# A change to a kernel

A Trainium2 kernel in Tile for eight cores. Each change is traced through the code before it is run; then its result is given, and at the end why.

## The inputs

From the reference program:

~~~python
kernel_name = 'mk_adj_preln_d2_adj_256_6af9d3'
~~~

The reference program's inputs, by name, type and shape, before any split over the cores:

~~~text
x: bfloat16 [128, 128, 256]
adj: bfloat16 [128, 128, 128]
L0_gnn_weight: bfloat16 [256, 256]
L0_gnn_bias: bfloat16 [256]
L1_gnn_fc_w: bfloat16 [256, 2048]
L1_gnn_fc_b: bfloat16 [2048]
L1_gnn_q_w: bfloat16 [256, 1]
L1_gnn_q_b: bfloat16 [1]
L1_gnn_k_w: bfloat16 [256, 1]
L1_gnn_k_b: bfloat16 [1]
L1_gnn_fp_w: bfloat16 [2048, 256]
L1_gnn_fp_b: bfloat16 [256]
~~~

## The kernel

This version passes the check below. Lines that stand in the diff are not repeated here, as marked.

~~~python
import numpy as np
import concourse.bass as bass
import concourse.tile as tile
from concourse import mybir
from concourse.masks import make_identity
ACT = mybir.ActivationFunctionType
OP = mybir.AluOpType
AX = mybir.AxisListType
F32 = mybir.dt.float32
BF = mybir.dt.bfloat16
P = 128
NG = 16
GS = 4
H = 8
D = 256
SHIFT = 39.6
ALL8 = ("core_a", "core_b", "hbm")
def input_shard_spec():
    return {
        "x": (ALL8, None, None),
        "adj": (ALL8, None, None),
        "L1_gnn_fc_w": (None, ALL8),
        "L1_gnn_fc_b": (ALL8,),
        "L1_gnn_fp_w": (ALL8, None),
    }
def kernel(tc, ins, outs):
# ... lines 27 to 33 stand in the diff
        tc.tile_pool(name="io", bufs=1) as io,
# ... lines 35 to 311 stand in the diff
~~~

## The check

Each version is built for the chip and then run in the instruction-level simulator with its race detector on. The run must end, and the outputs must be finite and agree with the reference within bounds. A version can fail by a data race, a semaphore race, a deadlock, NaN or inf, wrong values, a read of memory that it has not written, or a refusal by the build. The simulator fills memory that was never written with NaN and refuses most reads of bytes that still belong to an earlier tile. Tile gives a tile its slot at its first write; tiles of one tag take their slots in the order in which the code first writes them, while other ready work may be reordered; a deadlock over slots is found when the kernel is built.

## Change 1, to the kernel above

~~~diff
--- before.py
+++ after.py
@@ -27,7 +27,8 @@
     nc = tc.nc
     x, adj, out = ins["x"], ins["adj"], outs[0]
     groups = [list(range(8))]
-    MC = D + 2
+    MQ = D + 2
+    MC = D + 4
     PS = bass.MemoryType.PSUM
     with (
         tc.tile_pool(name="const", bufs=1) as cp,
@@ -35,277 +36,421 @@
         tc.tile_pool(name="work", bufs=2) as wk,
         tc.tile_pool(name="dram", bufs=2, space=bass.MemoryType.DRAM) as dp,
         tc.tile_pool(name="ps", bufs=1, space=PS) as ps,
+        tc.manual_schedule(),
     ):
+        NW = NG // GS
+        xv = x.rearrange("g n d -> n g d")
+        av = adj.rearrange("g n m -> n g m")
+        ov = out.rearrange("(r g) n d -> n r g d", r=8)
+        xs = [io.tile([P, GS, D], BF, name=f"x{G}") for G in range(NW)]
+        ads = [io.tile([P, GS, P], BF, name=f"a{G}") for G in range(NW)]
+        fcw = cp.tile([P, 2, D], BF, name="fcw")
+        fpx = cp.tile([P, 2, MQ], BF, name="fpx")
+        fcb = cp.tile([P, 2], BF, name="fcb")
+        w0 = cp.tile([P, 2, D], BF, name="w0")
+        b0 = cp.tile([P, D], BF, name="b0")
+        fpbc = cp.tile([P, 2], BF, name="fpbc")
+        qkb = cp.tile([P, 2], BF, name="qkb")
+        nc.sync.dma_start(out=fcw[:], in_=ins["L1_gnn_fc_w"].rearrange("(c p) d -> p c d", p=P))
+        nc.scalar.dma_start(out=fpx[:, :, D:D + 1], in_=ins["L1_gnn_q_w"].rearrange("(c p) d -> p c d", p=P))
+        nc.sync.dma_start(out=fpx[:, :, 0:D], in_=ins["L1_gnn_fp_w"].rearrange("(c p) d -> p c d", p=P))
+        nc.scalar.dma_start(out=fpx[:, :, D + 1:D + 2], in_=ins["L1_gnn_k_w"].rearrange("(c p) d -> p c d", p=P))
+        nc.sync.dma_start(out=xs[0][:], in_=xv[:, 0:GS, :])
+        nc.scalar.dma_start(out=fcb[:], in_=ins["L1_gnn_fc_b"].rearrange("(c p) -> p c", p=P))
+        nc.sync.dma_start(out=ads[0][:], in_=av[:, 0:GS, :])
+        nc.sync.dma_start(out=w0[:], in_=ins["L0_gnn_weight"].rearrange("(c p) d -> p c d", p=P))
+        nc.sync.dma_start(out=b0[:], in_=ins["L0_gnn_bias"][:].unsqueeze(0).to_broadcast([P, D]))
+        nc.sync.dma_start(out=xs[1][:], in_=xv[:, GS:2 * GS, :])
+        nc.sync.dma_start(out=ads[1][:], in_=av[:, GS:2 * GS, :])
+        nc.sync.dma_start(out=fpbc[:], in_=ins["L1_gnn_fp_b"].rearrange("(c p) -> p c", p=P))
+        nc.sync.dma_start(out=qkb[:, 0:1], in_=ins["L1_gnn_q_b"][:].unsqueeze(0).to_broadcast([P, 1]))
+        nc.sync.dma_start(out=qkb[:, 1:2], in_=ins["L1_gnn_k_b"][:].unsqueeze(0).to_broadcast([P, 1]))
+        def loads_late():
+            for G in range(2, NW):
+                nc.sync.dma_start(out=xs[G][:], in_=xv[:, G * GS:(G + 1) * GS, :])
+                nc.sync.dma_start(out=ads[G][:], in_=av[:, G * GS:(G + 1) * GS, :])
         ident = cp.tile([P, P], BF, name="ident")
         make_identity(nc, ident[:])
         maskg = cp.tile([P, GS, P], BF, name="maskg")
         maskh = cp.tile([P, H, P], BF, name="maskh")
         mg = cp.tile([P, GS], F32, name="mg")
         mh = cp.tile([P, H], F32, name="mh")
-        nc.vector.reduce_sum(out=mg[:], in_=ident[:, 0:GS * H].rearrange("p (g h) -> p g h", h=H), axis=AX.X)
-        nc.vector.reduce_sum(out=mh[:], in_=ident[:, 0:GS * H].rearrange("p (g h) -> p h g", h=H), axis=AX.X)
-        nc.vector.tensor_copy(maskg[:], mg[:].unsqueeze(2).to_broadcast([P, GS, P]))
-        nc.vector.tensor_copy(maskh[:], mh[:].unsqueeze(2).to_broadcast([P, H, P]))
-        xs, ads = [], []
-        xv = x.rearrange("g n d -> n g d")
-        av = adj.rearrange("g n m -> n g m")
-        for G in range(NG // GS):
-            xt = io.tile([P, GS, D], BF, name=f"x{G}")
-            at = io.tile([P, GS, P], BF, name=f"a{G}")
-            xs.append(xt)
-            ads.append(at)
-        fcw = cp.tile([P, 2, D], BF, name="fcw")
-        fpx = cp.tile([P, 2, MC], BF, name="fpx")
-        fcb = cp.tile([P, 2], BF, name="fcb")
-        w0 = cp.tile([P, 2, D], BF, name="w0")
-        b0 = cp.tile([P, D], BF, name="b0")
-        fpb = cp.tile([P, D], BF, name="fpb")
-        qkb = cp.tile([P, 2], BF, name="qkb")
-        nc.sync.dma_start(out=fcw[:], in_=ins["L1_gnn_fc_w"].rearrange("(c p) d -> p c d", p=P))
-        nc.sync.dma_start(out=xs[0][:], in_=xv[:, 0:GS, :])
-        nc.scalar.dma_start(out=fpx[:, :, 0:D], in_=ins["L1_gnn_fp_w"].rearrange("(c p) d -> p c d", p=P))
-        nc.scalar.dma_start(out=ads[0][:], in_=av[:, 0:GS, :])
-        nc.gpsimd.dma_start(out=fpx[:, :, D:D + 1], in_=ins["L1_gnn_q_w"].rearrange("(c p) d -> p c d", p=P))
-        nc.gpsimd.dma_start(out=fpx[:, :, D + 1:D + 2], in_=ins["L1_gnn_k_w"].rearrange("(c p) d -> p c d", p=P))
-        nc.gpsimd.dma_start(out=fcb[:], in_=ins["L1_gnn_fc_b"].rearrange("(c p) -> p c", p=P))
-        nc.scalar.dma_start(out=w0[:], in_=ins["L0_gnn_weight"].rearrange("(c p) d -> p c d", p=P))
-        nc.sync.dma_start(out=b0[:], in_=ins["L0_gnn_bias"][:].unsqueeze(0).to_broadcast([P, D]))
-        nc.sync.dma_start(out=fpb[:], in_=ins["L1_gnn_fp_b"][:].unsqueeze(0).to_broadcast([P, D]))
-        nc.gpsimd.dma_start(out=qkb[:, 0:1], in_=ins["L1_gnn_q_b"][:].unsqueeze(0).to_broadcast([P, 1]))
-        nc.gpsimd.dma_start(out=qkb[:, 1:2], in_=ins["L1_gnn_k_b"][:].unsqueeze(0).to_broadcast([P, 1]))
-        for G in range(1, NG // GS):
-            nc.sync.dma_start(out=xs[G][:], in_=xv[:, G * GS:(G + 1) * GS, :])
-            nc.sync.dma_start(out=ads[G][:], in_=av[:, G * GS:(G + 1) * GS, :])
-        nhalf = cp.tile([P, NG], F32, name="nhalf")
-        nc.gpsimd.memset(nhalf[:], -0.5)
         b0h = cp.tile([P, D], BF, name="b0h")
-        nc.vector.tensor_scalar(out=b0h[:], in0=b0[:], scalar1=0.5, scalar2=None, op0=OP.add)
+        fks = [cp.tile([P, 2, P], BF, name=f"fk{i}") for i in range(2)]
+        rsns = [cp.tile([P, P], BF, name=f"rsn{i}") for i in range(2)]
+        for i in range(2):
+            nc.gpsimd.memset(fks[i][:], 0.0)
+            nc.gpsimd.memset(rsns[i][:], 0.0)
+        def consts():
+            nc.vector.reduce_sum(out=mg[:], in_=ident[:, 0:GS * H].rearrange("p (g h) -> p g h", h=H), axis=AX.X)
+            nc.vector.reduce_sum(out=mh[:], in_=ident[:, 0:GS * H].rearrange("p (g h) -> p h g", h=H), axis=AX.X)
+            nc.vector.tensor_copy(maskg[:], mg[:].unsqueeze(2).to_broadcast([P, GS, P]))
+            nc.vector.tensor_copy(maskh[:], mh[:].unsqueeze(2).to_broadcast([P, H, P]))
         fct = cp.tile([P, 2, D], BF, name="fct")
-        ptw = ps.tile([P, 2, D], BF, name="ptw", tag="tp")
-        for dc in range(2):
-            for ic in range(2):
-                nc.tensor.transpose(ptw[:, dc, ic * P:(ic + 1) * P], fcw[:, ic, dc * P:(dc + 1) * P], ident[:])
-        nc.vector.tensor_copy(fct[:], ptw[:])
         fcbb = cp.tile([P, 2, P], BF, name="fcbb")
-        nc.vector.tensor_copy(fcbb[:], fcb[:].unsqueeze(2).to_broadcast([P, 2, P]))
-        msg = cp.tile([P, 3, MC], BF, name="msg")
-        for s in range(3):
-            pm = ps.tile([P, MC], F32, name="pm", tag="v", bufs=2)
+        msg = cp.tile([P, 2, MC], BF, name="msg")
+        mall = cp.tile([P, 8, 2, MC], BF, name="mall")
+        cb = cp.tile([P, D], F32, name="cb")
+        bqk = cp.tile([P, H, 2], F32, name="bqk")
+        def fold():
+            ptw = ps.tile([P, 2, D], BF, name="ptw", tag="tp")
             for dc in range(2):
-                lt = fct[:, dc, s * P:(s + 1) * P] if s < 2 else fcbb[:, dc, :]
-                nc.tensor.matmul(pm[:], lt, fpx[:, dc, :], start=dc == 0, stop=dc == 1)
-            nc.scalar.activation(msg[:, s, :], pm[:], ACT.Copy)
-        mall = cp.tile([P, 8, 3, MC], BF, name="mall")
-        with tc.collective(replica_groups=groups, shared_outs=[mall[:]], sems=1) as cc:
-            (recv,) = cc.sems
-            inc = cc.remote_dma_broadcast_einops(
-                mall[:].rearrange("p r s c -> p r (s c)"), msg[:].rearrange("p s c -> p (s c)"),
-                remote_sem=recv, repeat="R p f -> S p R f")
-            cc.wait_inc(recv, inc, acquire=[mall[:]])
-        cb = cp.tile([P, D], F32, name="cb")
-        nc.vector.reduce_sum(out=cb[:], in_=mall[:, :, 2, 0:D].rearrange("p h o -> p o h"), axis=AX.X)
-        nc.vector.tensor_tensor(out=cb[:], in0=cb[:], in1=fpb[:], op=OP.add)
-        bqk = cp.tile([P, H, 2], F32, name="bqk")
-        nc.vector.tensor_tensor(
-            out=bqk[:], in0=mall[:, :, 2, D:MC], in1=qkb[:].unsqueeze(1).to_broadcast([P, H, 2]), op=OP.add)
-        st = {}
-        def l0(G):
+                for ic in range(2):
+                    nc.tensor.transpose(ptw[:, dc, ic * P:(ic + 1) * P], fcw[:, ic, dc * P:(dc + 1) * P], ident[:])
+            nc.scalar.activation(fct[:], ptw[:], ACT.Copy)
+            nc.scalar.activation(fcbb[:], fcb[:].unsqueeze(2).to_broadcast([P, 2, P]), ACT.Copy)
+            for s in range(2):
+                pm = ps.tile([P, MC], F32, name="pm", tag="v", bufs=2)
+                for dc in range(2):
+                    nc.tensor.matmul(
+                        pm[:, 0:MQ], fct[:, dc, s * P:(s + 1) * P], fpx[:, dc, :], start=dc == 0, stop=dc == 1)
+                for dc in range(2):
+                    nc.tensor.matmul(
+                        pm[:, MQ:MQ + 1], fpx[:, dc, s * P:(s + 1) * P], fcb[:, dc:dc + 1],
+                        start=dc == 0, stop=dc == 1)
+                for dc in range(2):
+                    nc.tensor.matmul(
+                        pm[:, MQ + 1:MC], fcbb[:, dc, :], fpx[:, dc, D + s:D + s + 1],
+                        start=dc == 0, stop=dc == 1)
+                nc.scalar.activation(msg[:, s, :], pm[:], ACT.Copy)
+            with tc.collective(replica_groups=groups, shared_outs=[mall[:]], sems=1) as cc:
+                (recv,) = cc.sems
+                inc = cc.remote_dma_broadcast_einops(
+                    mall[:].rearrange("p r s c -> p r (s c)"), msg[:].rearrange("p s c -> p (s c)"),
+                    remote_sem=recv, repeat="R p f -> S p R f")
+                cc.wait_inc(recv, inc, acquire=[mall[:]])
+        def bias_qk():
+            nc.vector.tensor_tensor(
+                out=bqk[:], in0=mall[:, :, :, MC - 1], in1=qkb[:].unsqueeze(1).to_broadcast([P, H, 2]), op=OP.add)
+        def bias_row():
+            cbc = cp.tile([P, 2], F32, name="cbc")
+            nc.vector.reduce_sum(out=cbc[:], in_=mall[:, :, :, MQ].rearrange("p h c -> p c h"), axis=AX.X)
+            nc.vector.tensor_tensor(out=cbc[:], in0=cbc[:], in1=fpbc[:], op=OP.add)
+            cbb = cp.tile([P, 2, P], BF, name="cbb")
+            nc.vector.tensor_copy(cbb[:], cbc[:].unsqueeze(2).to_broadcast([P, 2, P]))
+            pcb = ps.tile([P, D], F32, name="pcb", tag="sm")
+            for oc in range(2):
+                nc.tensor.matmul(pcb[:, oc * P:(oc + 1) * P], cbb[:, oc, :], ident[:], start=True, stop=True)
+            nc.vector.tensor_copy(cb[:], pcb[:])
+        st = [dict() for _ in range(NW)]
+        def a_stats(G):
+            s = st[G]
             xg, ag = xs[G], ads[G]
-            s = st[G] = {}
             bn = wk.tile([P, GS, 6], F32, name="bn1")
             mv = wk.tile([P, GS, 2], F32, name="mv1")
+            rs1 = s["rs1"] = wk.tile([P, GS], F32, name="rs1")
+            r1 = s["r1"] = wk.tile([P, GS, D], BF, name="r1")
+            amax = s["amax"] = wk.tile([P, GS], F32, name="amax", bufs=3)
             for g in range(GS):
                 nc.vector.bn_stats(bn[:, g, :], xg[:, g, :])
                 nc.vector.bn_aggr(mv[:, g, :], bn[:, g, :])
-            rs1 = wk.tile([P, GS], F32, name="rs1")
-            nc.gpsimd.tensor_scalar(out=rs1[:], in0=mv[:, :, 1], scalar1=1e-5, scalar2=None, op0=OP.add)
-            nc.gpsimd.tensor_tensor(out=rs1[:], in0=rs1[:], in1=nhalf[:, 0:GS], op=OP.pow)
-            r1 = wk.tile([P, GS, D], BF, name="r1")
-            for g in range(GS):
                 nc.vector.tensor_scalar(
                     out=r1[:, g, :], in0=xg[:, g, :], scalar1=mv[:, g, 0:1], scalar2=0.0,
                     op0=OP.subtract, op1=OP.max)
-            amax = wk.tile([P, GS], F32, name="amax", bufs=3)
+            nc.vector.tensor_scalar(
+                out=rs1[:], in0=mv[:, :, 1], scalar1=1e-5, scalar2=-0.5, op0=OP.add, op1=OP.pow)
             nc.vector.reduce_max(out=amax[:], in_=ag[:], axis=AX.X)
-            dd = wk.tile([P, GS, P], F32, name="dd")
+        def a_prep(G):
+            s = st[G]
+            dd = wk.tile([P, GS, P], F32, name="dd", bufs=1)
             nc.gpsimd.tensor_tensor(
-                out=dd[:], in0=ag[:], in1=amax[:].unsqueeze(2).to_broadcast([P, GS, P]), op=OP.subtract)
-            ab = wk.tile([P, GS, P], BF, name="ab")
+                out=dd[:], in0=ads[G][:], in1=s["amax"][:].unsqueeze(2).to_broadcast([P, GS, P]), op=OP.subtract)
+            is1 = s["is1"] = wk.tile([P, GS], F32, name="is1", bufs=3)
+            gt1 = s["gt1"] = wk.tile([P, GS], F32, name="gt1", bufs=3)
+            nc.gpsimd.tensor_scalar(out=is1[:], in0=s["amax"][:], scalar1=1.0, scalar2=None, op0=OP.is_equal)
+            nc.gpsimd.tensor_scalar(
+                out=gt1[:], in0=s["amax"][:], scalar1=1.0, scalar2=float(np.exp(SHIFT)), op0=OP.is_gt, op1=OP.mult)
+            xb = s["xb"] = wk.tile([P, GS, D], BF, name="xb")
+            nc.gpsimd.tensor_tensor(
+                out=xb[:], in0=xs[G][:], in1=b0h[:].unsqueeze(1).to_broadcast([P, GS, D]), op=OP.add)
+            ab = s["ab"] = wk.tile([P, GS, P], BF, name="ab")
             nc.scalar.activation(ab[:], dd[:], ACT.Exp, scale=1e7)
-            pt = ps.tile([P, 2, GS, P], BF, name="pt", tag="tp")
-            for g in range(GS):
-                nc.tensor.transpose(pt[:, 0, g, :], ag[:, g, :], ident[:])
-            for g in range(GS):
-                nc.tensor.transpose(pt[:, 1, g, :], ab[:, g, :], ident[:])
-            adjt = wk.tile([P, GS, P], BF, name="adjt")
-            nc.vector.tensor_tensor(
-                out=adjt[:], in0=pt[:, 0], in1=rs1[:].unsqueeze(2).to_broadcast([P, GS, P]), op=OP.mult)
-            abt = wk.tile([P, GS, P], BF, name="abt", bufs=3)
-            nc.scalar.activation(abt[:], pt[:, 1], ACT.Copy)
-            is1 = wk.tile([P, GS], F32, name="is1", bufs=3)
-            gt1 = wk.tile([P, GS], F32, name="gt1", bufs=3)
-            nc.gpsimd.tensor_scalar(out=is1[:], in0=amax[:], scalar1=1.0, scalar2=None, op0=OP.is_equal)
-            nc.gpsimd.tensor_scalar(
-                out=gt1[:], in0=amax[:], scalar1=1.0, scalar2=float(np.exp(SHIFT)), op0=OP.is_gt, op1=OP.mult)
-            xb = wk.tile([P, GS, D], BF, name="xb")
+        def a_tr(G):
+            s = st[G]
+            pt = s["pt"] = ps.tile([P, 2, GS, P], BF, name="pt", tag="tp")
+            for g in range(GS):
+                nc.tensor.transpose(pt[:, 0, g, :], ads[G][:, g, :], ident[:])
+            for g in range(GS):
+                nc.tensor.transpose(pt[:, 1, g, :], s["ab"][:, g, :], ident[:])
+        def a_trev(G):
+            s = st[G]
+            adjt = s["adjt"] = wk.tile([P, GS, P], BF, name="adjt")
+            nc.vector.tensor_tensor(
+                out=adjt[:], in0=s["pt"][:, 0], in1=s["rs1"][:].unsqueeze(2).to_broadcast([P, GS, P]), op=OP.mult)
+            abt = s["abt"] = wk.tile([P, GS, P], BF, name="abt", bufs=3)
+            nc.scalar.activation(abt[:], s["pt"][:, 1], ACT.Copy)
+            s["x1"] = wk.tile([P, GS, D], BF, name="x1", bufs=3)
+            s["r2"] = wk.tile([P, GS, D], BF, name="r2")
+            s["bn2"] = wk.tile([P, GS, 6], F32, name="bn2")
+            s["mv2"] = wk.tile([P, GS, 2], F32, name="mv2")
+            s["rs2"] = wk.tile([P, GS], F32, name="rs2", bufs=3)
+            s["r2t"] = wk.tile([P, GS, 2, P], BF, name="r2t")
+            s["hb"] = wk.tile([P, GS, D], F32, name="hb", bufs=3)
+        def a_pa(G, pr):
+            s = st[G]
+            pa = s["pa", pr] = ps.tile([P, 2, 2, P], F32, name="pa", tag="l0", bufs=2)
+            for j in range(2):
+                for ic in range(2):
+                    nc.tensor.matmul(
+                        pa[:, j, ic, :], s["r1"][:, 2 * pr + j, ic * P:(ic + 1) * P], s["adjt"][:, 2 * pr + j, :],
+                        start=True, stop=True)
+        def a_aht(G, pr):
+            s = st[G]
+            aht = s["aht", pr] = wk.tile([P, 2, 2, P], BF, name="aht")
+            nc.scalar.activation(aht[:], s["pa", pr][:], ACT.Copy)
+        def a_po(G, pr):
+            s = st[G]
+            po = s["po", pr] = ps.tile([P, 2, D], F32, name="po", tag="l0", bufs=2)
+            for j in range(2):
+                for ic in range(2):
+                    nc.tensor.matmul(
+                        po[:, j, :], s["aht", pr][:, j, ic, :], w0[:, ic, :], start=ic == 0, stop=ic == 1)
+        def a_x1(G, pr):
+            s = st[G]
+            nc.vector.tensor_tensor(
+                out=s["x1"][:, 2 * pr:2 * pr + 2, :], in0=s["po", pr][:], in1=s["xb"][:, 2 * pr:2 * pr + 2, :],
+                op=OP.add)
+        def a_ln2(G, g):
+            s = st[G]
+            nc.vector.bn_stats(s["bn2"][:, g, :], s["x1"][:, g, :])
+            nc.vector.bn_aggr(s["mv2"][:, g, :], s["bn2"][:, g, :])
+            nc.vector.tensor_scalar(
+                out=s["r2"][:, g, :], in0=s["x1"][:, g, :], scalar1=s["mv2"][:, g, 0:1], scalar2=0.0,
+                op0=OP.subtract, op1=OP.max)
+        def a_rs2(G):
+            s = st[G]
+            nc.vector.tensor_scalar(
+                out=s["rs2"][:], in0=s["mv2"][:, :, 1], scalar1=1e-5, scalar2=-0.5, op0=OP.add, op1=OP.pow)
+        def a_pr2(G, pr):
+            s = st[G]
+            if pr == 0:
+                s["pr2"] = ps.tile([P, GS, 2, P], BF, name="pr2", tag="tp")
+            for g in (2 * pr, 2 * pr + 1):
+                for ic in range(2):
+                    nc.tensor.transpose(s["pr2"][:, g, ic, :], s["r2"][:, g, ic * P:(ic + 1) * P], ident[:])
+        def a_r2t(G, pr):
+            s = st[G]
+            nc.scalar.activation(s["r2t"][:, 2 * pr:2 * pr + 2], s["pr2"][:, 2 * pr:2 * pr + 2], ACT.Copy)
+        def a_hb(G):
+            s = st[G]
+            for g in range(GS):
+                nc.gpsimd.tensor_scalar(
+                    out=s["hb"][:, g, :], in0=s["r2"][:, g, :], scalar1=s["rs2"][:, g:g + 1], scalar2=0.0,
+                    op0=OP.mult, op1=OP.add)
             nc.gpsimd.tensor_tensor(
-                out=xb[:], in0=xg[:], in1=b0h[:].unsqueeze(1).to_broadcast([P, GS, D]), op=OP.add)
-            x1 = wk.tile([P, GS, D], BF, name="x1", bufs=3)
-            bn2 = wk.tile([P, GS, 6], F32, name="bn2")
-            mv2 = wk.tile([P, GS, 2], F32, name="mv2")
-            r2 = wk.tile([P, GS, D], BF, name="r2", bufs=3)
-            for pr in range(GS // 2):
-                pa = ps.tile([P, 2, 2, P], F32, name="pa", tag="l0", bufs=2)
-                for j in range(2):
-                    for ic in range(2):
-                        nc.tensor.matmul(
-                            pa[:, j, ic, :], r1[:, 2 * pr + j, ic * P:(ic + 1) * P], adjt[:, 2 * pr + j, :],
-                            start=True, stop=True)
-                aht = wk.tile([P, 2, 2, P], BF, name="aht")
-                nc.scalar.activation(aht[:], pa[:], ACT.Copy)
-                po = ps.tile([P, 2, D], F32, name="po", tag="l0", bufs=2)
-                for j in range(2):
-                    for ic in range(2):
-                        nc.tensor.matmul(po[:, j, :], aht[:, j, ic, :], w0[:, ic, :], start=ic == 0, stop=ic == 1)
-                nc.vector.tensor_tensor(
-                    out=x1[:, 2 * pr:2 * pr + 2, :], in0=po[:], in1=xb[:, 2 * pr:2 * pr + 2, :], op=OP.add)
-            for g in range(GS):
-                nc.vector.bn_stats(bn2[:, g, :], x1[:, g, :])
-                nc.vector.bn_aggr(mv2[:, g, :], bn2[:, g, :])
-                nc.vector.tensor_scalar(
-                    out=r2[:, g, :], in0=x1[:, g, :], scalar1=mv2[:, g, 0:1], scalar2=0.0,
-                    op0=OP.subtract, op1=OP.max)
-            rs2 = wk.tile([P, GS], F32, name="rs2", bufs=3)
-            nc.gpsimd.tensor_scalar(out=rs2[:], in0=mv2[:, :, 1], scalar1=1e-5, scalar2=None, op0=OP.add)
-            nc.gpsimd.tensor_tensor(out=rs2[:], in0=rs2[:], in1=nhalf[:, 0:GS], op=OP.pow)
-            pr2 = ps.tile([P, GS, 2, P], BF, name="pr2", tag="tp")
+                out=s["hb"][:], in0=s["hb"][:], in1=cb[:].unsqueeze(1).to_broadcast([P, GS, D]), op=OP.add)
+        def b_pq(G):
+            s = st[G]
+            pq = s["pq"] = ps.tile([P, GS, H, 2], F32, name="pq", tag="sm")
             for g in range(GS):
                 for ic in range(2):
-                    nc.tensor.transpose(pr2[:, g, ic, :], r2[:, g, ic * P:(ic + 1) * P], ident[:])
-            r2t = wk.tile([P, GS, 2, P], BF, name="r2t", bufs=3)
-            nc.scalar.activation(r2t[:], pr2[:], ACT.Copy)
-            hb = wk.tile([P, GS, D], F32, name="hb", bufs=3)
-            for g in range(GS):
-                nc.gpsimd.tensor_scalar(
-                    out=hb[:, g, :], in0=r2[:, g, :], scalar1=rs2[:, g:g + 1], scalar2=0.0, op0=OP.mult, op1=OP.add)
-            nc.gpsimd.tensor_tensor(
-                out=hb[:], in0=hb[:], in1=cb[:].unsqueeze(1).to_broadcast([P, GS, D]), op=OP.add)
-            s.update(x1=x1, rs2=rs2, r2t=r2t, hb=hb, abt=abt, is1=is1, gt1=gt1)
-        def l1a(G):
-            s = st[G]
-            r2t, rs2 = s["r2t"], s["rs2"]
-            pq = ps.tile([P, GS, H, 2], F32, name="pq", tag="sm")
-            for g in range(GS):
-                for ic in range(2):
-                    nc.tensor.matmul(pq[:, g], r2t[:, g, ic, :], mall[:, :, ic, D:MC], start=ic == 0, stop=ic == 1)
-            kq = wk.tile([P, GS, H, 2], F32, name="kq")
-            nc.vector.tensor_tensor(
-                out=kq[:].rearrange("p g h t -> p g (h t)"), in0=pq[:].rearrange("p g h t -> p g (h t)"),
-                in1=rs2[:].unsqueeze(2).to_broadcast([P, GS, 2 * H]), op=OP.mult)
+                    nc.tensor.matmul(
+                        pq[:, g], s["r2t"][:, g, ic, :], mall[:, :, ic, D:MQ], start=ic == 0, stop=ic == 1)
+        def b_kq(G):
+            s = st[G]
+            kq = s["kq"] = wk.tile([P, GS, H, 2], F32, name="kq")
+            nc.vector.tensor_tensor(
+                out=kq[:].rearrange("p g h t -> p g (h t)"), in0=s["pq"][:].rearrange("p g h t -> p g (h t)"),
+                in1=s["rs2"][:].unsqueeze(2).to_broadcast([P, GS, 2 * H]), op=OP.mult)
             nc.vector.tensor_tensor(
                 out=kq[:].rearrange("p g h t -> p g (h t)"), in0=kq[:].rearrange("p g h t -> p g (h t)"),
                 in1=bqk[:].rearrange("p h t -> p (h t)").unsqueeze(1).to_broadcast([P, GS, 2 * H]), op=OP.add)
-            fk = wk.tile([P, 2, P], BF, name="fk")
-            nc.gpsimd.memset(fk[:], 0.0)
-            eq = wk.tile([P, GS, H], F32, name="eq")
+        def b_exp(G):
+            s = st[G]
+            fk, kq = fks[G % 2], s["kq"]
+            e01 = s["e01"] = wk.tile([P, GS, H], F32, name="e01")
+            eq = s["eq"] = wk.tile([P, GS, H], F32, name="eq")
+            nc.scalar.activation(e01[:], kq[:, :, :, 1], ACT.Exp, scale=0.01)
+            nc.scalar.activation(eq[:], kq[:, :, :, 0], ACT.Exp, scale=0.99)
             nc.scalar.activation(
                 fk[:, 0, 0:GS * H].rearrange("p (g h) -> p g h", h=H), kq[:, :, :, 1], ACT.Exp, scale=0.99)
-            nc.scalar.activation(eq[:], kq[:, :, :, 0], ACT.Exp, scale=0.99)
-            e01 = wk.tile([P, GS, H], F32, name="e01")
-            nc.scalar.activation(e01[:], kq[:, :, :, 1], ACT.Exp, scale=0.01)
+        def b_fk(G):
+            s = st[G]
+            fk, eq = fks[G % 2], s["eq"]
+            gsc = s["gsc"] = wk.tile([P, GS, H], F32, name="gsc")
+            nc.vector.tensor_tensor(
+                out=gsc[:], in0=s["e01"][:], in1=s["rs2"][:].unsqueeze(2).to_broadcast([P, GS, H]), op=OP.mult)
             nc.vector.tensor_tensor(
                 out=eq[:], in0=eq[:], in1=s["is1"][:].unsqueeze(2).to_broadcast([P, GS, H]), op=OP.mult)
             nc.vector.tensor_tensor(
                 out=fk[:, 1, 0:GS * H].rearrange("p (g h) -> p g h", h=H), in0=eq[:],
                 in1=s["gt1"][:].unsqueeze(2).to_broadcast([P, GS, H]), op=OP.add)
-            e01b = wk.tile([P, GS, H], BF, name="e01b")
-            nc.gpsimd.tensor_copy(e01b[:], e01[:])
-            gsc = wk.tile([P, GS, H], F32, name="gsc")
-            nc.vector.tensor_tensor(
-                out=gsc[:], in0=e01[:], in1=rs2[:].unsqueeze(2).to_broadcast([P, GS, H]), op=OP.mult)
-            pf = ps.tile([P, 2, P], BF, name="pf", tag="tp")
+            e01b = s["e01b"] = wk.tile([P, GS, H], BF, name="e01b")
+            nc.gpsimd.tensor_copy(e01b[:], s["e01"][:])
+        def b_pf(G):
+            s = st[G]
+            pf = s["pf"] = ps.tile([P, 2, P], BF, name="pf", tag="tp")
             for j in range(2):
-                nc.tensor.transpose(pf[:, j, :], fk[:, j, :], ident[:])
-            lk = wk.tile([P, GS, P], BF, name="lk")
-            nc.vector.tensor_tensor(
-                out=lk[:], in0=maskg[:], in1=pf[:, 0:1, :].to_broadcast([P, GS, P]), op=OP.mult)
-            rf = wk.tile([P, H, P], BF, name="rf")
-            nc.vector.tensor_tensor(
-                out=rf[:], in0=maskh[:], in1=pf[:, 1:2, :].to_broadcast([P, H, P]), op=OP.mult)
-            en = wk.tile([P, GS, H, P], BF, name="en")
-            psm = ps.tile([P, GS, H], F32, name="psm", tag="sm")
-            for g in range(GS):
-                for hh in range(2):
-                    py = ps.tile([P, 4, P], F32, name="py", tag="y", bufs=2)
-                    nc.tensor.matmul(py[:], lk[:, g, :], rf[:, 4 * hh:4 * hh + 4, :], start=True, stop=True)
-                    nc.vector.scalar_tensor_tensor(
-                        out=en[:, g, 4 * hh:4 * hh + 4, :], in0=py[:], scalar=1.0,
-                        in1=s["abt"][:, g:g + 1, :].to_broadcast([P, 4, P]), op0=OP.max, op1=OP.mult)
-                for h in range(H):
-                    nc.tensor.matmul(psm[:, g, h:h + 1], en[:, g, h, :], e01b[:, g, h:h + 1], start=True, stop=True)
-            rsn = wk.tile([P, P], BF, name="rsn")
-            nc.gpsimd.memset(rsn[:], 0.0)
+                nc.tensor.transpose(pf[:, j, :], fks[G % 2][:, j, :], ident[:])
+        def b_lr(G):
+            s = st[G]
+            lk = s["lk"] = wk.tile([P, GS, P], BF, name="lk")
+            nc.vector.tensor_tensor(
+                out=lk[:], in0=maskg[:], in1=s["pf"][:, 0:1, :].to_broadcast([P, GS, P]), op=OP.mult)
+            rf = s["rf"] = wk.tile([P, H, P], BF, name="rf")
+            nc.vector.tensor_tensor(
+                out=rf[:], in0=maskh[:], in1=s["pf"][:, 1:2, :].to_broadcast([P, H, P]), op=OP.mult)
+            s["en"] = wk.tile([P, GS, H, P], BF, name="en")
+            s["psm"] = ps.tile([P, GS, H], F32, name="psm", tag="sm")
+        def b_py(G, g, hh):
+            s = st[G]
+            py = s["py", g, hh] = ps.tile([P, 4, P], F32, name="py", tag="y", bufs=2)
+            nc.tensor.matmul(py[:], s["lk"][:, g, :], s["rf"][:, 4 * hh:4 * hh + 4, :], start=True, stop=True)
+        def b_en(G, g, hh):
+            s = st[G]
+            nc.vector.scalar_tensor_tensor(
+                out=s["en"][:, g, 4 * hh:4 * hh + 4, :], in0=s["py", g, hh][:], scalar=1.0,
+                in1=s["abt"][:, g:g + 1, :].to_broadcast([P, 4, P]), op0=OP.max, op1=OP.mult)
+        def b_sum(G, g):
+            s = st[G]
+            for h in range(H):
+                nc.tensor.matmul(
+                    s["psm"][:, g, h:h + 1], s["en"][:, g, h, :], s["e01b"][:, g, h:h + 1], start=True, stop=True)
+        def b_rs(G):
+            s = st[G]
+            rsn = rsns[G % 2]
             with nc.allow_low_precision(reason="softmax reciprocal feeds a bf16 matmul operand"):
-                nc.vector.reciprocal(rsn[:, 0:GS * H], psm[:].rearrange("p g h -> p (g h)"))
+                nc.vector.reciprocal(rsn[:, 0:GS * H], s["psm"][:].rearrange("p g h -> p (g h)"))
             pn = ps.tile([P, P], BF, name="pn", tag="tp")
             nc.tensor.transpose(pn[:], rsn[:], ident[:])
             rst = wk.tile([GS * H, P], BF, name="rst")
             nc.vector.tensor_copy(rst[:], pn[0:GS * H, :])
             rd = dp.tile([GS * H, P], BF, name="rd")
             nc.sync.dma_start(out=rd[:], in_=rst[:])
-            rsb = wk.tile([P, GS, H * P], BF, name="rsb")
+            rsb = s["rsb"] = wk.tile([P, GS, H * P], BF, name="rsb", bufs=1)
             nc.sync.dma_start(
                 out=rsb[:].rearrange("p g f -> p (g f)"),
                 in_=rd[:].rearrange("a b -> (a b)").unsqueeze(0).to_broadcast([P, GS * H * P]))
-            for g in range(GS):
-                nc.vector.tensor_tensor(
-                    out=en[:, g].rearrange("p h n -> p (h n)"), in0=en[:, g].rearrange("p h n -> p (h n)"),
-                    in1=rsb[:, g], op=OP.mult)
-            s.update(en=en, gsc=gsc)
-        def l1b(G):
-            s = st[G]
-            r2t, gsc, en = s["r2t"], s["gsc"], s["en"]
-            for pr in range(GS // 2):
-                vs = []
-                for j in range(2):
-                    g = 2 * pr + j
-                    v = wk.tile([P, H, D], BF, name="v", bufs=6)
-                    for hp in range(H // 2):
-                        pv = ps.tile([P, 2, D], F32, name="pv", tag="v", bufs=2)
-                        for ic in range(2):
-                            nc.tensor.matmul(
-                                pv[:], r2t[:, g, ic, :], mall[:, 2 * hp:2 * hp + 2, ic, 0:D],
-                                start=ic == 0, stop=ic == 1)
-                        for k in range(2):
-                            h = 2 * hp + k
-                            nc.scalar.activation(v[:, h, :], pv[:, k, :], ACT.Copy, scale=gsc[:, g, h:h + 1])
-                    vs.append(v)
-                pav = ps.tile([P, 2, D], F32, name="pav", tag="l0", bufs=2)
-                for j in range(2):
-                    for h in range(H):
-                        nc.tensor.matmul(
-                            pav[:, j, :], en[:, 2 * pr + j, h, :], vs[j][:, h, :], start=h == 0, stop=h == H - 1)
-                t = wk.tile([P, 2, D], F32, name="t")
-                nc.vector.tensor_tensor(out=t[:], in0=pav[:], in1=s["hb"][:, 2 * pr:2 * pr + 2, :], op=OP.add)
-                th = t
-                nc.scalar.activation(th[:], t[:], ACT.Tanh, scale=0.5)
-                o = wk.tile([P, 2, D], BF, name="o", bufs=3)
-                nc.vector.scalar_tensor_tensor(
-                    out=o[:], in0=th[:], scalar=0.5, in1=s["x1"][:, 2 * pr:2 * pr + 2, :], op0=OP.mult, op1=OP.add)
-                idx = G * 2 + pr
-                ev = io.tile([P, 8, 2, D], BF, name="ev", bufs=4)
-                with tc.collective(replica_groups=groups, shared_outs=[ev[:]], sems=1) as cc:
-                    (recv,) = cc.sems
-                    inc = cc.remote_dma_broadcast_einops(
-                        ev[:].rearrange("p r g d -> p r (g d)"), o[:].rearrange("p g d -> p (g d)"),
-                        remote_sem=recv, repeat="R p f -> S p R f")
-                    cc.wait_inc(recv, inc, acquire=[ev[:]])
-                ov = out.rearrange("(r g) n d -> n r g d", r=8)
-                for j in range(2):
-                    nc.sync.dma_start(out=ov[:, :, 2 * idx + j, :], in_=ev[:, :, j, :])
-        l0(0)
-        for G in range(NG // GS):
-            l1a(G)
-            if G + 1 < NG // GS:
-                l0(G + 1)
-            l1b(G)
+        def b_norm(G, g):
+            s = st[G]
+            e = s["en"][:, g].rearrange("p h n -> p (h n)")
+            nc.vector.tensor_tensor(out=e, in0=e, in1=s["rsb"][:, g], op=OP.mult)
+        def v_mm(G, g, hp):
+            s = st[G]
+            if hp == 0:
+                s["v", g] = wk.tile([P, H, D], BF, name="v", bufs=8)
+            pv = s["pv", g, hp] = ps.tile([P, 2, D], F32, name="pv", tag="v", bufs=2)
+            for ic in range(2):
+                nc.tensor.matmul(
+                    pv[:], s["r2t"][:, g, ic, :], mall[:, 2 * hp:2 * hp + 2, ic, 0:D],
+                    start=ic == 0, stop=ic == 1)
+        def v_ev(G, g, hp):
+            s = st[G]
+            for k in range(2):
+                h = 2 * hp + k
+                nc.scalar.activation(
+                    s["v", g][:, h, :], s["pv", g, hp][:, k, :], ACT.Copy, scale=s["gsc"][:, g, h:h + 1])
+        def c_av(G, g):
+            s = st[G]
+            pr, j = divmod(g, 2)
+            if j == 0:
+                s["pav", pr] = ps.tile([P, 2, D], F32, name="pav", tag="l0", bufs=2)
+            for h in range(H):
+                nc.tensor.matmul(
+                    s["pav", pr][:, j, :], s["en"][:, g, h, :], s["v", g][:, h, :], start=h == 0, stop=h == H - 1)
+        def c_t(G, pr):
+            s = st[G]
+            t = s["t", pr] = wk.tile([P, 2, D], F32, name="t")
+            nc.vector.tensor_tensor(out=t[:], in0=s["pav", pr][:], in1=s["hb"][:, 2 * pr:2 * pr + 2, :], op=OP.add)
+        def c_tanh(G, pr):
+            t = st[G]["t", pr]
+            nc.scalar.activation(t[:], t[:], ACT.Tanh, scale=0.5)
+        def c_o(G, pr):
+            s = st[G]
+            o = s["o", pr] = wk.tile([P, 2, D], BF, name="o", bufs=3)
+            nc.vector.scalar_tensor_tensor(
+                out=o[:], in0=s["t", pr][:], scalar=0.5, in1=s["x1"][:, 2 * pr:2 * pr + 2, :],
+                op0=OP.mult, op1=OP.add)
+        def c_send(G, pr):
+            s = st[G]
+            ev = s["ev", pr] = io.tile([P, 8, 2, D], BF, name="ev", bufs=4)
+            with tc.collective(replica_groups=groups, shared_outs=[ev[:]], sems=1) as cc:
+                (recv,) = cc.sems
+                inc = cc.remote_dma_broadcast_einops(
+                    ev[:].rearrange("p r g d -> p r (g d)"), s["o", pr][:].rearrange("p g d -> p (g d)"),
+                    remote_sem=recv, repeat="R p f -> S p R f")
+                cc.wait_inc(recv, inc, acquire=[ev[:]])
+        def c_out(G, pr):
+            idx = G * 2 + pr
+            for j in range(2):
+                nc.sync.dma_start(out=ov[:, :, 2 * idx + j, :], in_=st[G]["ev", pr][:, :, j, :])
+        events = []
+        def at(t, fn, *a):
+            events.append((t, len(events), fn, a))
+        def stage_a(G, t):
+            at(t, a_tr, G)
+            at(t + 0.6, a_trev, G)
+            at(t + 1.5, a_pa, G, 0)
+            at(t + 1.8, a_aht, G, 0)
+            at(t + 2.0, a_pa, G, 1)
+            at(t + 2.5, a_aht, G, 1)
+            at(t + 2.9, a_po, G, 0)
+            at(t + 3.4, a_x1, G, 0)
+            at(t + 3.6, a_po, G, 1)
+            at(t + 4.1, a_x1, G, 1)
+            for g in range(GS):
+                at(t + 4.2 + 0.6 * g, a_ln2, G, g)
+            at(t + 5.6, a_pr2, G, 0)
+            at(t + 6.0, a_r2t, G, 0)
+            at(t + 6.6, a_rs2, G)
+            at(t + 7.0, a_pr2, G, 1)
+            at(t + 7.4, a_r2t, G, 1)
+            at(t + 7.6, a_hb, G)
+        def stage_b(G, t, step):
+            at(t, b_pq, G)
+            at(t + 0.3, b_kq, G)
+            at(t + 0.7, b_exp, G)
+            at(t + 1.2, b_fk, G)
+            at(t + 1.7, b_pf, G)
+            at(t + 2.0, b_lr, G)
+            for i in range(8):
+                g, hh = divmod(i, 2)
+                tt = t + 2.6 + step * i
+                at(tt, b_py, G, g, hh)
+                at(tt + 0.3, b_en, G, g, hh)
+                if hh:
+                    at(tt + 1.3, b_sum, G, g)
+            at(t + 2.6 + step * 7 + 1.4, b_rs, G)
+        def stage_v(G, t, step):
+            for u in range(16):
+                g, hp = divmod(u, 4)
+                at(t + step * u, v_mm, G, g, hp)
+                at(t + step * u + 0.5, v_ev, G, g, hp)
+        def stage_c(G, t, step):
+            for g in range(GS):
+                at(t + 0.6 * g, b_norm, G, g)
+                at(t + 0.8 + step * g, c_av, G, g)
+                if g % 2:
+                    tt = t + 0.8 + step * g + 1.2
+                    at(tt, c_t, G, g // 2)
+                    at(tt + 0.6, c_tanh, G, g // 2)
+                    at(tt + 1.2, c_o, G, g // 2)
+                    at(tt + 1.5, c_send, G, g // 2)
+                    at(tt + 7.0, c_out, G, g // 2)
+        at(2.9, fold)
+        at(3.0, consts)
+        at(3.2, lambda: nc.vector.tensor_scalar(
+            out=b0h[:], in0=b0[:], scalar1=0.5, scalar2=None, op0=OP.add))
+        at(3.7, a_stats, 0)
+        at(4.0, a_prep, 0)
+        stage_a(0, 7.0)
+        at(10.0, loads_late)
+        at(8.5, a_stats, 1)
+        at(8.6, a_prep, 1)
+        at(12.5, bias_qk)
+        at(13.9, bias_row)
+        T = [14.0, 29.0, 48.0, 67.0, 83.0]
+        for k in range(-1, NW):
+            t = T[k + 1]
+            if k + 1 < NW:
+                stage_b(k + 1, t, 1.1)
+                stage_v(k + 1, t + 1.8, 0.9)
+            if k >= 0:
+                stage_c(k, t + 0.5, 2.0)
+            if k + 2 < NW:
+                stage_a(k + 2, t + 5.0)
+            if k + 3 < NW:
+                at(t + 13.0, a_stats, k + 3)
+                at(t + 14.5, a_prep, k + 3)
+        for _, _, fn, a in sorted(events, key=lambda e: e[:2]):
+            fn(*a)
~~~

### Trace

1. Hunks in order.
 - Hunk 1: `MQ = D + 2` = 258 and `MC = D + 4` = 260. The message loses its third slab and gains two bias columns.
 - Hunk 2, opening: `tc.manual_schedule()` is entered. Loads move to the sync and scalar queues; `fpb` becomes `fpbc` [P, 2]; `fks` and `rsns` become persistent tiles zeroed once.
 - Hunk 2, `fold`, `bias_qk`, `bias_row`: `msg` is [P, 2, 260], `mall` [P, 8, 2, 260]; a new PSUM tile `pcb` takes tag `sm`.
 - Hunk 2, pieces `a_*`, `b_*`, `v_*`, `c_*`: the old `l0`, `l1a`, `l1b` are cut up. Tag `tp` (bufs=1) serves `ptw`, `pt`, `pr2`, `pf`, `pn`; `sm` (1) serves `pcb`, `pq`, `psm`; `v`, `l0`, `y` have 2 each. `r2t`, `r2` drop to 2 buffers, `dd` and `rsb` to 1.
 - Hunk 2, tail: `events` is sorted by time and emitted in that order.

2. PSUM space. `pt` is 2·4·128·2 = 2048 bytes, one bank, and `pr2` is the same. `pv`, `pa`, `py` are 512 fp32, one bank each. The sum is tp 1 + sm 1 + v 2 + l0 2 + y 2 = 8 banks of 8, which fits.

3. Does `pm` lose partial sums when three groups share a bank? Each group runs `dc` 0 then 1 before the next group opens with `start=dc == 0`. A `first_mm` clears bits and not data, as the Trainium skill says of PSUM, and no earlier group adds afterwards. The columns 0:258, 258 and 259 are disjoint, so the data stand.

4. Bias algebra. Column `MQ` is fpᵀ·fcb for output rows s·128.., so the sum over `mall[:, :, :, MQ]` plus `fpbc` is the bias by partition. `cbb` broadcasts it, and the product with `ident` turns it into a row on all partitions in `pcb`. Column 259 uses `fpx[:, dc, D + s]`, the q column at s=0 and the k column at s=1, matching `qkb`. The shapes [P, H, 2] agree. `fcb` and `fpx` both use "(c p)".

5. Early emission. `fold` and `consts` come at 2.9 and 3.0, `b0h` at 3.2, `a_stats(0)` 3.7, `a_prep(0)` 4.0, `a_tr(0)` 7.0, `bias_qk` 12.5, `bias_row` 13.9. Each is emitted after its producer: `b0h` precedes the `xb` add, and `cb` precedes `a_hb(0)` at 14.6.

6. First trip across the a/b boundary. `stage_a(0, 7.0)` gives: `a_pr2(0,0)` 12.6, `a_r2t(0,0)` 13.0, `a_rs2` 13.6, `a_pr2(0,1)` 14.0, `a_r2t(0,1)` 14.4. `stage_b(0, 14.0)` puts `b_pq(0)` at 14.0. Is r2t complete there? `b_pq` loops `for g in range(GS)` and reads `s["r2t"][:, g, ic, :]` for g = 0..3. The half g = 2, 3 is written only by `a_r2t(0,1)` at 14.4, which is emitted later. So the code order is read, then write: group 0's `r2t` slot is in first use, and its second half has never been written when the matmul reads it. A dependency tracker orders the later write behind this read, so nothing repairs it. This would be a read of unwritten bytes in a run.

7. Same boundary for later groups. `stage_a(1, 19.0)` ends `a_r2t(1,1)` at 26.4 and `b_pq(1)` is at 29.0; group 2 is 41.4 against 48.0, group 3 is 60.4 against 67.0. Only group 0 has the inversion.

8. Tag `tp`, one slot, walked in emission order. `ptw` 2.9; `pt(0)` 7.0, read 7.6; `pr2(0)` 12.6 to 14.4; `pf(0)` 15.7, read 16.0; `pt(1)` 19.0, read 19.6; `pr2(1)` first written 24.6. The last accesses of `pr2(1)` are the transposes of `a_pr2(1,1)` at 19+7.0 = 26.0 and the copy of `a_r2t(1,1)` at 26.4. `b_rs(0)` falls at 14+2.6+7.7+1.4 = 25.7, and holds `pn = ps.tile([P, P], BF, name="pn", tag="tp")` followed by `nc.tensor.transpose(pn[:], rsn[:], ident[:])`.

9. Can `pn(0)` get its slot at 25.7? The slot belongs to `pr2(1)` until all its accessors finish, the transposes of 26.0 among them. Those are TensorE instructions emitted after `pn`'s transpose on TensorE. With `manual_schedule` the sorted list is the evident issue order, and MATMULs start and complete in program order on that engine by the Trainium skill. So `pn`'s transpose waits for release of `pr2(1)`, while the release needs a transpose queued behind it. That is a cycle, and `bufs=1` leaves no second slot.

10. Is the cycle an accident of one trip? For group 2, `pr2(2)` lives 39.6 to 41.4 with its second transposes at 41.0, and `b_rs(1)` is at 40.7. For group 3, `pr2(3)` lives 58.6 to 60.4 and `b_rs(2)` is at 59.7. All three interleave the same way. `b_rs(3)` at 78.7 has no neighbour in the tag.

11. The other tags. `sm`: `pcb` is finished at 13.9, `pq(0)` is read at 14.3, `psm(0)` is used from about 19.0 to 25.7, and `pq(1)` is at 29.0; no overlap. `v`: writes are 0.9 apart with reads 0.5 later, well inside two slots. `y`: 1.1 apart, read after 0.3.

12. `l0`: `pav(0, pr 1)` lives 34.3 to 37.5, while `pa(2,0)` is 35.5 to 35.8, `pa(2,1)` 36.0 to 36.5 and `po(2,0)` 36.9 to 37.4. One slot is held by `pav` and the other passes among the rest if slots come from a free pool, so no cycle follows there.

13. Removed memsets. `fks[i]` and `rsns[i]` are zeroed once; later writes touch only columns 0:GS*H = 0:32, so columns 32:128 stay zero. Reuse two groups later is a plain write after read on tracked tiles. `rsb` with one buffer: `b_norm(0)` ends at 31.3, before `b_rs(1)` at 40.7.

14. Weighing. Two faults are on the page. The slot cycle in `tp` between `pn(0)` and the split `pr2(1)` stops the kernel while slots are being laid out, so it is met at the build. The early read of `r2t` by `b_pq(0)` would appear only when a built kernel runs; it is what remains if the scheduler lifts the 26.0 transposes above `pn`. The forecast is a deadlock over the single `tp` slot, with the unwritten read as the second candidate.

Verdict before the run: it deadlocks (chance of passing: 4 in 100).

### Result

The version deadlocked.

~~~text
concourse.bass_interp.DeadlockException: Deadlock detected!
Tile pn_555 (needed by I-556, InstMatmult from kernel.py::315) is waiting for a slot of tag 'tp' of pool 'ps' (bufs=1); all of that tag's slots are held by pr2_530.
If the tiles on a line above must be live at the same time, raise bufs= for their tag or give some of them another tag.
Core 0, ins I-558, InstTensorCopy from kernel.py::317 deadlocked waiting for instruction I-556, InstMatmult from kernel.py::315 to complete in instruction I-558
Core 0, ins I-560, InstDMACopy from kernel.py::319 deadlocked waiting for instruction I-558, InstTensorCopy from kernel.py::317 to complete in instruction I-560
Core 0, ins I-562, InstDMACopy from kernel.py::321 deadlocked waiting for instruction I-560, InstDMACopy from kernel.py::319 to complete in instruction I-562
Core 0, ins I-564, InstMatmult from kernel.py::334 deadlocked waiting for instruction I-556, InstMatmult from kernel.py::315 to start in instruction I-564
Core 0, ins I-565, InstMatmult from kernel.py::334 deadlocked waiting for instruction I-564, InstMatmult from kernel.py::334 to start in instruction I-565
Core 0, ins I-566, InstMatmult from kernel.py::230 deadlocked waiting for instruction I-565, InstMatmult from kernel.py::334 to start in instruction I-566
Core 0, ins I-567, InstMatmult from kernel.py::230 deadlocked waiting for instruction I-566, InstMatmult from kernel.py::230 to start in instruction I-567
Core 0, ins I-568, InstMatmult from kernel.py::230 deadlocked waiting for instruction I-567, InstMatmult from kernel.py::230 to start in instruction I-568
Core 0, ins I-569, InstMatmult from kernel.py::230 deadlocked waiting for instruction I-566, InstMatmult from concourse/ker
~~~

## Trying a fix

Steps 8 and 9 found it: pn_555 is the `pn` of `b_rs(0)`, its transpose I-556 on line 315; pr2_530 is `pr2(1)`, split around it. The repair emits `b_rs` after `a_r2t(·, 1)`. Step 6's early `r2t` read needs `stage_a(0)` sooner. The message is cut.

~~~diff
--- before.py
+++ after.py
@@ -411,5 +411,5 @@
                 if hh:
                     at(tt + 1.3, b_sum, G, g)
-            at(t + 2.6 + step * 7 + 1.4, b_rs, G)
+            at(t + 2.6 + step * 7 + 2.2, b_rs, G)
         def stage_v(G, t, step):
             for u in range(16):
@@ -434,5 +434,5 @@
         at(3.7, a_stats, 0)
         at(4.0, a_prep, 0)
-        stage_a(0, 7.0)
+        stage_a(0, 6.5)
         at(10.0, loads_late)
         at(8.5, a_stats, 1)
~~~

`b_rs` moves to 26.5, 41.5 and 60.5, after the `pr2` copies at 26.4, 41.4 and 60.4, and before the next `pf`. Group 0's second `r2t` copy moves to 13.9, before `b_pq(0)` at 14.0; `a_hb(0)` at 14.1 still follows `bias_row` at 13.9. `psm` and `rsb` stay free in time, and no buffer is added. The residual risk is `l0`, which needs slots from a free pool beside `pav`, or a numeric fault never yet run. Chance of passing: 85 in 100.

The patched version stopped with an error in the simulator.

~~~text
concourse.bass_interp.WorkerFailure: Worker process crashed during simulation: 1 (exit code 1), 2 (exit code 1), 3 (exit code 1), 4 (exit code 1), 5 (exit code 1), 6 (exit code 1), 7 (exit code 1), 8 (exit code 1)
Worker 1 raised NotImplementedError: DVE TensorScalarPtr out=[dt.float32@rs1_198_set:[[4, 128], [1, 4]]] in=[dt.float32@mv1_197_set+1:[[8, 128], [2, 4]], 0.00001, -0.5] op0=AluOpType.add reverse0=False op1=AluOpType.pow reverse1=False apply_transpose=False is_tensor_scalar_addr=False is_scalar_tensor_tensor=False is_tensor_tensor_scan=False negate_second_output=False  update:S[DVE_88]+=2 layer=timed_kernel: pow has no VectorE implementation on trn2 (neuron-cc rejects it); use GpSimd
(The other workers' errors are in this exception's `raised`, and on stderr.)
~~~

### A second try, on top of the first

The slot deadlock is gone: the kernel was built and the simulator ran. The first try's cause held, and its patch left standing a fault that the deadlock had hidden. Worker 1 rejects a vector `TensorScalarPtr` with op0 add and op1 pow, 0.00001 and -0.5, from mv1_197 into rs1_198: the `rs1` instruction of `a_stats`. The message says that pow has no VectorE implementation on trn2. The change set this off when it moved `rs1` from `nc.gpsimd` to `nc.vector` and dropped `nhalf`. `a_rs2` holds the same slip for `rs2`, so two places need mending. A repair can supply pow on GpSimd. The removed pair, an add by `tensor_scalar` and a pow by `tensor_tensor` against `nhalf`, passed the check before, so it is restored in both places with the tile it reads.

~~~diff
--- before.py
+++ after.py
@@ -77,4 +77,6 @@
         mh = cp.tile([P, H], F32, name="mh")
         b0h = cp.tile([P, D], BF, name="b0h")
+        nhalf = cp.tile([P, GS], F32, name="nhalf")
+        nc.gpsimd.memset(nhalf[:], -0.5)
         fks = [cp.tile([P, 2, P], BF, name=f"fk{i}") for i in range(2)]
         rsns = [cp.tile([P, P], BF, name=f"rsn{i}") for i in range(2)]
@@ -148,6 +150,6 @@
                     out=r1[:, g, :], in0=xg[:, g, :], scalar1=mv[:, g, 0:1], scalar2=0.0,
                     op0=OP.subtract, op1=OP.max)
-            nc.vector.tensor_scalar(
-                out=rs1[:], in0=mv[:, :, 1], scalar1=1e-5, scalar2=-0.5, op0=OP.add, op1=OP.pow)
+            nc.gpsimd.tensor_scalar(out=rs1[:], in0=mv[:, :, 1], scalar1=1e-5, scalar2=None, op0=OP.add)
+            nc.gpsimd.tensor_tensor(out=rs1[:], in0=rs1[:], in1=nhalf[:], op=OP.pow)
             nc.vector.reduce_max(out=amax[:], in_=ag[:], axis=AX.X)
         def a_prep(G):
@@ -220,6 +222,7 @@
         def a_rs2(G):
             s = st[G]
-            nc.vector.tensor_scalar(
-                out=s["rs2"][:], in0=s["mv2"][:, :, 1], scalar1=1e-5, scalar2=-0.5, op0=OP.add, op1=OP.pow)
+            nc.gpsimd.tensor_scalar(
+                out=s["rs2"][:], in0=s["mv2"][:, :, 1], scalar1=1e-5, scalar2=None, op0=OP.add)
+            nc.gpsimd.tensor_tensor(out=s["rs2"][:], in0=s["rs2"][:], in1=nhalf[:], op=OP.pow)
         def a_pr2(G, pr):
             s = st[G]
~~~

Both vector pows become the GpSimd pair that the kernel before the change ran. `nhalf` is written before the first `a_stats` and costs 32 bytes per partition. Emission order is kept: `rs1` precedes `a_trev`, and `rs2` precedes `a_hb` and `b_kq`, so no slot wait turns round. The remaining vector ops have no pow. The risk is a later fault, in the new bias columns or the collectives, since the run stopped early. Chance of passing: 86 in 100.

The patched version passed the check.

The run confirms that the program with all edits is built, runs and agrees with the reference; it was not run on a chip. No run tested the `stage_a(0, 6.5)` edit alone. The patch cures both faults shown. It gives up the later start of `stage_a(0)`, `b_rs` at its earlier time, and the change's move of the two pows to VectorE. The first try's "needs `stage_a(0)` sooner" is too strong: a later `stage_b(0)` would also put `b_pq(0)` after the copy.

## Why change 1 failed

A tile of a one-slot tag can be written only if every access of the slot's present holder can finish without it. The message states the wait, and `tc.manual_schedule()` with the sorted `events` fixes the order on TensorE. Before the change, `l0` wrote all eight `pr2` transposes and their copy together, with no `pn` between them, and no manual order was in force.

The second fault has its own rule, stated by the second message: pow has no VectorE implementation on trn2, and the compiler rejects it. The earlier kernel ran it on `nc.gpsimd`. The deadlock hid this fault, since the ordering of the instructions never ended.

On a chip. The build stops while the instructions are being ordered, so no program exists and nothing reaches a chip.

The trace in hindsight. The forecast of a deadlock over `tp` was right. Steps 8 and 9 decided it and hold, and step 10 recounts the same interleave for two later groups: 39.6, 40.7, 41.0 and 58.6, 59.7, 60.0. The result bears out the issue order that step 9 took from the sorted list, since matmuls wait for an earlier one "to start".

The trace does not mention the move of pow to `nc.vector` in `a_stats` and `a_rs2`; the one in `a_stats` was refused once the deadlock was gone, and the one in `a_rs2` was mended before any run reported it. Step 6, the `b_pq(0)` read at 14.0 before `a_r2t(0,1)` at 14.4, was never run unmended. In the patched version that copy comes at 13.9.

To carry over. When a hand-ordered schedule splits one tile's accesses over several events, list every other tile of its tag whose first write is emitted between the first and last access. Where the tag has no free slot for that write, check whether any remaining access waits for it, by the order on its engine or through data. When an instruction moves to another engine, check that the engine has its operation.
